# A change to a kernel

A Trainium2 kernel in raw Bass. Each change is traced through the code before it is run; then its result is given, and at the end why.

## The inputs

From the reference program:

~~~python
kernel_name = 'mk_audio_tower_d1_tok_audfeat256_r4_3b5fea'
~~~

The reference program's inputs, by name, type and shape:

~~~text
x: float32 [4, 750, 128]
L0_tok_kernel: float32 [3, 128, 64]
L0_tok_bias: float32 [64]
L0_tok_beta: float32 [64]
L0_tok_moving_mean: float32 [64]
L0_tok_moving_var: float32 [64]
L0_attn_Wqkv: float32 [64, 1536]
L0_attn_bqkv: float32 [1536]
L0_attn_W0: float32 [512, 64]
L0_attn_b0: float32 [64]
L0_ffn_w1s: float32 [255, 64]
L0_ffn_b1s: float32 [255]
L0_ffn_w2s: float32 [255, 64, 64]
L0_ffn_b2s: float32 [255, 64]
~~~

## The kernel

This version passes the check below. Parts that the changes do not touch are left out, as marked.

~~~python
from contextlib import ExitStack
import numpy as np
import concourse.bass as bass
from concourse import mybir
B, NIN, CIN = 4, 750, 128
TAPS, D = 3, 64
N = NIN - TAPS + 1
H = 8
NPAIR = H // 2
DEPTH = 8
NODES = 2 ** DEPTH - 1
LEAVES = 2 ** (DEPTH - 1)
P = 128
NT = -(-N // P)
START = [min(t * P, N - P) for t in range(NT)]
DUP = NT * P - N
# ... lines 17 to 22 stand in the diff
TT = B * NT
XP = 125
XB = NIN // XP
T = B * N
LN_GROUPS = (((0, 0), (0, 1), (0, 2), (1, 1), (1, 2), (1, 3)), ((0, 3), (0, 4), (0, 5), (1, 0), (1, 4), (1, 5)),
# ... lines 28 to 30 left out
PAD = 752
XW = T + 2
LN_GROUPS = (((0, 0), (0, 1), (0, 2), (1, 1), (1, 2), (1, 3)), ((0, 3), (0, 4), (0, 5), (1, 0), (1, 4), (1, 5)),
# ... lines 34 to 41 left out
C_ONE, C_W, C_H, C_ID = D, D + 1, D + 1 + DEPTH, 2 * D + 1 + DEPTH
RW = C_ID + 1
# ... lines 44 to 49 left out
def tower(nc, x, k_tok, bias, beta, mean, var, Wqkv, bqkv, W0, b0, w1s, b1s, w2s, b2s, rows, hbuf, out):
# ... lines 51 to 54 left out
    X = mybir.AxisListType.X
    ctx = ExitStack()
    with ctx:
        def sb(name, shape, dt=f32):
            return ctx.enter_context(nc.sbuf_tensor(name, shape, dt))
        def sem(name):
            return ctx.enter_context(nc.semaphore(name))
# ... lines 62 to 69 left out
        xhT = sb("xhT", [P, XW], f16)
        wq = sb("wq", [P, 2, 2 * H * D + H * D], f16)
        q32 = sb("q32", [P, 2, PAD])
        k32 = sb("k32", [P, 2, PAD])
        qk = sb("qk", [P, 3, PAD])
        va = sb("va", [P, 8 * PAD])
        xrow = sb("xrow", [P, TT, RW])
        xT2 = sb("xT2", [D + 1, NT * P])
        lm = sb("lm", [P, 2, NT, 256])
        L, M = lm[:, 0], lm[:, 1]
        ML = sb("ML", [P, NT, 256])
        gt = sb("gt", [P, NT, LEAVES])
        m7 = sb("m7", [P, TT, LEAVES], bf16)
        run = sb("run", [P, NT + 1, LEAVES], bf16)
        xin = lm[0:XP].rearrange("p a t n -> p (a t n)")[:, 0:B * XB * CIN].rearrange(
            "p (j c) -> p j c", c=CIN)
        xT = ML[:].rearrange("p t n -> p (t n)")[:, 0:B * NIN // 2].bitcast(bf16).rearrange("p (r n) -> p r n", r=B)
# ... lines 87 to 93 stand in the diff
        hn = m7[:].rearrange("p t n -> p (t n)").bitcast(f32).rearrange("p (b t d) -> p b t d", b=B, t=NT)
# ... lines 95 to 111 left out
        cb = sb("cb", [35, H * D], f16)
        pick = sb("pick", [35, 3, P], f16)
        w1n = sb("w1n", [P, 2, D])
        w1T = sb("w1T", [D + 1, 256])
        idf = sb("idf", [P, P])
        idb = sb("idb", [P, P], bf16)
        idh = sb("idh", [P, P], f16)
        tri = sb("tri", [P, P], bf16)
        tri_i = sb("tri_i", [P, P], bf16)
        ones = sb("ones", [P, P], bf16)
        sel = sb("sel", [P, 2])
        valid = sb("valid", [P, NT])
# ... lines 124 to 130 stand in the diff
        rank = sb("rank", [P, TT])
        leaf = sb("leaf", [P, TT])
# ... lines 133 to 152 left out
        yv = va[:, z0 + 2 * DEPTH * D:z0 + 4 * DEPTH * D].rearrange("p (r c) -> p r c", r=2)
        xsT = qk[:].rearrange("p j n -> p (j n)")[:, 0:3 * 512].rearrange("p (r c) -> p r c", r=3)
# ... lines 155 to 160 stand in the diff
        def banks(k):
            return k + 3 * max(0, k - ST_TILES)
        (s_par, s_w, s_bq, s_w0, s_w1, s_b1, s_tab, s_low, s_fill, s_id, s_segs, s_sego) = [
            sem(n) for n in ("params_in", "wqkv_in", "bq_in", "w0_in", "w1_in",
                             "b1_in", "table_in", "low_table_in", "rows_filled", "consts_ready", "own_slots_written",
                             "overflow_written")]
        (s_sgn, s_xtp, s_xtc, s_cv, s_h, s_hn, s_sum, s_rs, s_xn, s_hi, s_xhl, s_xhp, s_xhT, s_wh, s_wq, s_bnb, s_kq,
# ... lines 168 to 175 stand in the diff
        s_xin = [sem(f"x_in{b}") for b in range(B)]
        s_xsr = [sem(f"rows_in{r}") for r in range(NX)]
        s_outr = [sem(f"out_written{r}") for r in range(NO)]
        s_st = [sem(f"stacks_in{r}") for r in range(3)]
        (s_dd, s_ex, s_at, s_wyv, s_hy, s_h2, s_c2, s_ss2, s_xh2, s_ml, s_lg, s_m7, s_rk, s_gelu) = [sem(n) for n in (
            "diag_shifted", "diag_exp", "at_ready", "av_weighted", "av_added", "h2_sums", "ln2_squares", "ln2_sumsq",
            "xhat2_ready", "masked_logits", "path_logits", "leaf_masks", "ranks", "gelu_done")]
# ... lines 183 to 185 left out
        (s_b0, s_bnp, s_bn, s_bq8, s_z7, s_zl, s_xp, s_xc, s_y, s_yv, s_wy, s_sl, s_yo) = [sem(n) for n in (
            "b0_in", "bn_by_feature", "bn_ready", "q_bias_ready", "w7_zeros", "low_zeros", "xs_T", "xsT_copied", "y_ready", "y_moved", "weighted", "levels_summed", "rows_out")]
        vs, ps_, as_ = sem("vector_step"), sem("pool_step"), sem("scalar_step")
        def chain(engine, s):
            n = [0]
            def link(ins):
                n[0] += 1
                ins.then_inc(s, 1)
                engine.wait_ge(s, n[0])
# ... lines 195 to 240 stand in the diff
        freed.update({f: (s_fd, n + 1) for n, f in enumerate(by_dve)})
# ... lines 242 to 254 stand in the diff
            link(ops.tensor_scalar(gt[:, :, 0:LEAVES - 1], L[:, :, 0:LEAVES - 1], 0.0, None, ALU.is_gt))
            for lv in range(DEPTH - 1):
                n = 2 ** lv
                par_ = M[:, :, n - 1:2 * n - 1]
                kid = M[:, :, 2 * n - 1:4 * n - 1].rearrange("p t (n c) -> p t n c", c=2)
                link(ops.tensor_tensor(kid[:, :, :, 1], par_, gt[:, :, n - 1:2 * n - 1], ALU.mult))
                link(ops.tensor_tensor(kid[:, :, :, 0], par_, kid[:, :, :, 1], ALU.subtract))
        def leaf_masks(b, eng, ops, link):
            if b >= 1:
                eng.wait_ge(s_lg, b)
            ops.tensor_tensor(ML[:, :, 0:NODES], M[:, :, 0:NODES], L[:, :, 0:NODES], ALU.mult).then_inc(s_ml, 1)
            t0 = b * NT
            link(ops.tensor_tensor(m7[:, t0:t0 + NT, :], M[:, :, LEAVES - 1:NODES],
                                   valid[:].unsqueeze(2).to_broadcast([P, NT, LEAVES]), ALU.mult))
            if b >= 1:
                link(ops.tensor_tensor(run[:, 0, :], run[:, NT, :], ones[:], ALU.mult))
            for j in range(NT):
                link(ops.tensor_tensor(run[:, j + 1, :], run[:, j, :], m7[:, t0 + j, :], ALU.add))
            eng.sem_inc(s_m7, 1)
        block = ctx.enter_context(nc.Block())
        @block.sync
        def _(sp):
# ... lines 277 to 303 left out
            def h_in(b, groups):
# ... lines 305 to 307 left out
                for t in range(NT):
                    m = min(HALF, CLASS_N[CLASSES[t // 2]] - HALF * (t % 2))
                    r0 = b * N + TOKEN0[t]
                    sp.dma_start(xrow[0:m, b * NT + t, C_H:C_ID], hbuf[r0:r0 + 3 * m - 2:3, :]).then_inc(s_hr[b], 16)
            wv = w2s.rearrange("n d o -> d n o")
# ... lines 313 to 319 stand in the diff
                        sp.wait_ge(s_lo, 2 * w + 1)
                    dst = slice(half_ * D, (half_ + 1) * D)
# ... lines 322 to 341 left out
                if w == 5:
                    sp.dma_start(rows.rearrange("(t p) c -> p t c", p=P),
                                 zrow[:].unsqueeze(1).to_broadcast([P, F_TILES, RW])).then_inc(s_fill, 16)
                if w == 7:
                    sp.dma_start(w7[0:D, :].rearrange("p (n o) -> p n o", o=D),
                                 wv[:, LEAVES - 1:, :]).then_inc(s_tab, 16)
# ... lines 348 to 354 stand in the diff
                if src is bv:
                    sp.wait_ge(s_zl, 1)
                for e0, lvs in LOW:
                    m = 2 ** lvs[-1]
                    dst = tv[rows_, e0:e0 + m * len(lvs), :].rearrange("p (m s) o -> p m s o", s=len(lvs))
# ... lines 360 to 385 left out
        def _(pool):
# ... lines 387 to 471 left out
            def qk_prod(w):
# ... lines 473 to 476 left out
                gp.tensor_tensor(qk[:, w % 3, 0:N], q32[:, w % 2, 0:N], k32[:, w % 2, 0:N],
                                 ALU.mult).then_inc(s_prod, 1)
            def qk_lo(w):
# ... lines 480 to 495 stand in the diff
                link(gp.tensor_scalar(ln2[:, 2, :], ln2[:, 0, :], -1.0 / D, 0.0, ALU.mult, ALU.add))
                link(gp.tensor_tensor(cent[:, 0], xrow[:, bt, C_H:C_ID],
                                      ln2[:, 2, :].unsqueeze(2).to_broadcast([P, NT, D]), ALU.add))
                gp.tensor_tensor(sq[:], cent[:, 0], cent[:, 0], ALU.mult).then_inc(s_c2, 1)
            def ln2_rstd(b):
                pool.wait_ge(s_ss2, b + 1)
                link(gp.tensor_scalar(ln2[:, 2, :], ln2[:, 1, :], 1.0 / D, LN_EPS, ALU.mult, ALU.add))
                link(gp.tensor_tensor(ln2[:, 3, :], ln2[:, 2, :], half[:, 0:NT], ALU.pow))
# ... lines 504 to 511 left out
            def own_slots(b):
                if b == 0:
                    pool.wait_ge(s_fill, 16)
                pool.wait_ge(s_slot, b + 1)
                for t in range(b * NT, (b + 1) * NT):
                    scatter(t, slot, s_segs)
# ... lines 518 to 529 left out
            for u in range(NU + NPAIR):
                b, ph = u // NPAIR - 1, u % NPAIR
# ... lines 532 to 534 left out
                if u + AHEAD < NU:
# ... lines 536 to 564 stand in the diff
            link(gp.memset(xsT[D:P], 0.0))
            pool.sem_inc(s_zl, 1)
# ... lines 567 to 570 left out
            FIRST = 6
# ... lines 572 to 589 left out
        def _(pe):
# ... lines 591 to 598 stand in the diff
                xp = z[:, 0:384].bitcast(bf16).rearrange("p (j n) -> p j n", j=XB)
                for j in range(XB):
                    last = nc.tensor.transpose(xp[:, j, 0:XP], sgn[:, b * XB + j, :], idb[0:XP, 0:XP])
# ... lines 602 to 621 left out
            for n in range(2):
                last = mm(Z[3][:, 512 + n * D:512 + (n + 1) * D], bnp[:, n:n + 1].to_broadcast([D, P]), idf[0:D, 0:D],
                          start=True, stop=True)
# ... lines 625 to 651 stand in the diff
                    last = nc.tensor.transpose(z[0:D, h * D:(h + 1) * D], wst[0:D, g * H * D + h:(g + 1) * H * D:H],
                                               idf[0:D, 0:D])
                last.then_inc(s_full, 1)
            def v_times_w0(g):
# ... lines 656 to 658 left out
                for h in range(H):
                    last = mm(z[:, h * D:(h + 1) * D], wvT[:, h].rearrange("p a c -> p (a c)"), w0n[:, h, :],
                              start=True, stop=True)
                last.then_inc(s_full, 1)
            def v_bias_w0():
                z = take(("cb", 0))
                pe.wait_ge(s_bq, 32)
# ... lines 666 to 683 stand in the diff
                    last = mm(zt, pick[:, g, 0:XP], cb[:, js], start=False, stop=True)
                last.then_inc(s_full, 1)
            def w1_T():
                z = take(("w1", 0))
                pe.wait_ge(s_w1, 32)
# ... lines 689 to 734 stand in the diff
                    xhat_T(f[1], take(f)).then_inc(s_full, 1)
                elif kind == "cv":
                    conv(f[1], take(f)).then_inc(s_full, 1)
# ... lines 738 to 742 left out
                    v_bias_w0()
# ... lines 744 to 764 stand in the diff
                    if u < NU:
                        scores(u, i)
# ... lines 767 to 773 stand in the diff
            mm(U[:, 128:256], og[:].to_broadcast([P, P]), tri[:], start=True, stop=True)
            mm(U[:, 256:257], tri_i[:], og[:], start=True, stop=True).then_inc(s_pre, 1)
# ... lines 776 to 853 left out
        def _(act):
# ... lines 855 to 874 left out
            def xhat_copy(b, z):
                xp = z[:, 0:384].bitcast(f16)
                j = 0
                while j < NT:
                    xb, t = LN_GROUPS[b][j]
# ... lines 880 to 883 left out
                    c1 = min(c0 + n * P, START[-1]) if t < NT - 1 else N
# ... lines 885 to 907 stand in the diff
                act.wait_ge(*freed["cb", 0])
                act.wait_ge(s_id, 2)
                sc_.copy(cb[0:3, :], c32[:, 0, :]).then_inc(s_ch, 1)
            def v_bias_low():
                act.wait_ge(s_cl, 1)
# ... lines 913 to 927 stand in the diff
                elif kind == "wt":
                    if f[1]:
                        act.wait_ge(*full(("wm", f[1] - 1)))
                    sc_.copy(wvT, z[0:D, 0:H * D].rearrange("p (h c) -> p h c", h=H).unsqueeze(2).to_broadcast(
                        [D, H, 2, D])).then_inc(s_fa, 1)
                elif kind == "w1":
                    act.wait_ge(s_id, 2)
# ... lines 935 to 959 stand in the diff
                sc_.copy(mw[:, 0, g * H * D:(g + 1) * H * D], zone(("wm", g))[:, 0:H * D]).then_inc(s_mhi, 1)
            act.wait_ge(s_xtp, 1)
            x_copy(0, Z[0]).then_inc(s_xtc, 1)
# ... lines 963 to 968 left out
            w_hi(2)
# ... lines 970 to 979 stand in the diff
            take(("xh", 1))
            x_hi(2)
            for u in range(NU + NPAIR):
                for i in range(2 * NT):
                    if u < NU:
# ... lines 985 to 997 stand in the diff
            def path_weights(m):
# ... lines 999 to 1023 left out
        def _(dve):
# ... lines 1025 to 1034 left out
            def center(b, z):
# ... lines 1036 to 1049 left out
                link(v.tensor_tensor(sq[:], c, c, ALU.mult))
                link(v.tensor_reduce(l[:, 1, :], sq[:], X, ALU.add))
# ... lines 1052 to 1058 stand in the diff
            def normalise(b):
                l = ln1[:, b % 2]
# ... lines 1061 to 1086 left out
            center(2, zone(("cv", 2)))
# ... lines 1088 to 1122 stand in the diff
                dve.wait_ge(s_mhi, g + 1)
# ... lines 1124 to 1136 stand in the diff
                dve.wait_ge(s_rk, b + 1)
                static_slots(b)
            def take(f):
                kind = f[0]
                if kind == "cv":
                    center(f[1], zone(f))
                elif kind == "wm":
# ... lines 1144 to 1155 stand in the diff
                dve.wait_ge(s_c2, b + 1)
                v.tensor_reduce(ln2[:, 1, :], sq[:], X, ALU.add).then_inc(s_ss2, 1)
            def ln2_last():
                bt = slice((B - 1) * NT, TT)
# ... lines 1160 to 1179 left out
            def path_logits(b):
                dve.wait_ge(s_ml, b + 1)
                for lv in range(DEPTH):
                    n = 2 ** lv
                    last = v.tensor_reduce(lg[:, b * NT:(b + 1) * NT, lv], ML[:, :, n - 1:2 * n - 1], X, ALU.add)
                last.then_inc(s_lg, 1)
                dve.wait_ge(s_lg, b + 1)
            for u in range(NU + NPAIR):
                b, ph = u // NPAIR - 1, u % NPAIR
                for i in range(2 * NT):
                    if u < NU:
# ... lines 1191 to 1218 stand in the diff
            link(v.tensor_scalar(ogi[:, 1:2], ogi[:, 0:1], 5, None, ALU.arith_shift_right))
# ... lines 1220 to 1283 left out
def kernel(**inputs):
# ... lines 1285 to 1289 left out
    for name in _INS:
        a = np.ascontiguousarray(inputs[name])
        arrays[f"in_{name}"] = a
        args.append(nc.dram_tensor(f"in_{name}", a.shape, _mybir.dt.from_np(a.dtype), kind="ExternalInput").ap())
# ... lines 1294 to 1299 left out
~~~

## The check

Each version is built for the chip and then run in the instruction-level simulator with its race detector on. The run must end, and the outputs must be finite and agree with the reference within bounds. A version can fail by a data race, a semaphore race, a deadlock, NaN or inf, wrong values, a read of memory that it has not written, or a refusal by the build. The simulator fills memory that was never written with NaN and refuses most reads of bytes that still belong to an earlier tile.

## Change 1, to the kernel above

~~~diff
--- before.py
+++ after.py
@@ -17,6 +17,8 @@
 CLASSES = (1, 2, 0)
 CLASS_N = {0: 250, 1: 249, 2: 249}
 CLASS_AT = {1: 0, 2: 249, 0: 498}
+PSUM_AT = {1: 0, 2: 249, 0: 512}
+PARTS = {1: (1, 2), 2: (0,)}
 HALF = 125
 KST = [CLASS_AT[c] + HALF * h for c in CLASSES for h in range(2)]
 TOKEN0 = [3 * HALF * h + c for c in CLASSES for h in range(2)]
@@ -87,7 +89,7 @@
         o_mw, o_pr, o_wv, o_end = 3 * H * D, 6 * H * D, 6 * H * D + 2 * NT * P, 8 * H * D + 2 * NT * P
         wst = va[:, 0:o_mw]
         mw = va[:, o_mw:o_pr].bitcast(f16).rearrange("p (a n) -> p a n", a=2)
-        prod = va[:, o_pr:o_wv].rearrange("p (r t a o) -> p r t a o", r=2, t=NT, a=2)
+        prod = va[:, o_pr:o_wv].rearrange("p (r n) -> p r n", r=2)
         wvT = va[0:D, o_wv:o_end].rearrange("p (h a c) -> p h a c", h=H, a=2)
         sgn = qk[0:XP].rearrange("p j n -> p (j n)")[:, 0:B * XB * CIN // 2].bitcast(bf16).rearrange(
             "p (j c) -> p j c", c=CIN)
@@ -124,7 +126,7 @@
         dup_out = sb("dup_out", [P, NT])
         nm = sb("nm", [P, 4, 2 * NT])
         sm = sb("sm", [P, 4, 2 * NT])
-        at = sb("at", [P, 4, 2 * NT])
+        at = sb("at", [P, 8, 2 * NT])
         ln1 = sb("ln1", [P, 2, 4, NT])
         ln2 = sb("ln2", [P, 4, NT])
         lg = sb("lg", [P, TT, DEPTH])
@@ -155,6 +157,7 @@
         NO = 12
         yo = lm[:].rearrange("p a t n -> p (a t n)")[:, 0:NO * D].rearrange("p (r c) -> p r c", r=NO)
         Z = [ctx.enter_context(nc.psum_tensor(f"Z{i}", [P, 1024], f32)) for i in range(4)]
+        E = [Z[3][:, 0:512], Z[3][:, 512:1024]]
         NY = 6
         def y_bank(n):
             return Z[1 + n // 2 % 3][:, 512 * (n % 2):512 * (n % 2) + 512]
@@ -168,8 +171,8 @@
          s_hb) = [sem(n) for n in (
             "signs", "x_blocks_T", "x_blocks_copied", "conv_done", "bn_scaled", "h_ready", "ln_sums", "ln_rstd", "ln_x",
             "x_hi", "x_lo", "xhat_T", "xhat_copied", "wq_hi", "wq_split", "bn_rows", "kq_ready", "h_plus_b0")]
-        (s_full, s_fa, s_fd, s_max, s_qc, s_kc, s_lo, s_prod, s_mhi, s_ch, s_cl, s_cb) = [sem(n) for n in (
-            "psum_filled", "psum_freed_by_act", "psum_freed_by_dve", "maxima", "qk_hi_q", "qk_hi_k", "qk_lo", "qk_prod",
+        (s_full, s_fa, s_fd, s_score, s_exp, s_first, s_pf, s_max, s_qc, s_kc, s_lo, s_prod, s_mhi, s_ch, s_cl, s_cb) = [sem(n) for n in (
+            "bank_filled", "bank_freed_by_act", "bank_freed_by_dve", "scores", "exps", "first_qk_out", "first_qk", "maxima", "qk_hi_q", "qk_hi_k", "qk_lo", "qk_prod",
             "vw0_hi", "bias_row_hi", "bias_row_lo", "bias_rows")]
         s_hw = [sem(f"h_rows_written{g}") for g in range(B)]
         s_hr = [sem(f"h_rows_in{b}") for b in range(B)]
@@ -195,46 +198,52 @@
             return link
         NU = B * NPAIR
         AHEAD = 2
-        FIRST = [("q", 0), ("k", 0), ("q", 1), ("k", 1), ("xb", 2), ("xb", 3), ("xh", 1), ("cv", 2)]
+        LASTB = NU - NPAIR
+        FIRST = [("xb", 2), ("xb", 3), ("xh", 1), ("cv", 2)]
         def fills(u, i):
             b, ph = u // NPAIR - 1, u % NPAIR
             f = []
-            if 1 <= u <= NU and i == 0:
-                f.append(("d", u - 1))
-            if u + AHEAD < NU and i in (1, 3):
-                f.append(("qk"[i // 2], u + AHEAD))
-            f += {(0, 4): [("xh", 2)], (0, 5): [("cv", 3)], (0, 7): [("wt", 0)], (0, 9): [("wm", 0)],
-                  (0, 11): [("wt", 1)], (1, 2): [("wm", 1)], (1, 4): [("xh", 3)], (1, 5): [("wt", 2)],
-                  (1, 7): [("wm", 2)], (1, 9): [("cb", 0)], (1, 11): [("w1", 0)], (2, 5): [("y", 0)],
-                  (2, 9): [("y", 1)]}.get((u, i), [])
-            if 3 <= u <= NU and i == 5:
-                f.append(("y", u - 1))
-            if b >= 0 and ph == 2:
-                f += {5: [("t", b)], 8: [("l", b, 0)], 10: [("l", b, 1)]}.get(i, [])
-            if b >= 1 and (ph == 3 if b < B - 1 else ph == 1) and i == 7:
-                f.append(("r", b - 1))
-            if b == B - 1 and ph == 3 and i == 11:
-                f.append(("r", b))
+            if 1 <= u <= NU and i < 3:
+                f.append(("d", u - 1, i))
+            if u + AHEAD < NU and 3 <= i <= 6:
+                f.append(("q" if i < 5 else "k", u + AHEAD, 2 - i % 2))
+            f += {(0, 1): [("wt", 0)], (0, 7): [("wm", 0)], (0, 8): [("xh", 2)], (0, 9): [("cv", 3)],
+                  (0, 11): [("wt", 1)], (1, 7): [("wm", 1)], (1, 8): [("xh", 3)], (1, 9): [("wt", 2)],
+                  (1, 11): [("wm", 2)], (2, 7): [("cb", 0)], (2, 9): [("w1", 0)]}.get((u, i), [])
+            if 0 <= b < B - 1 and ph < 2 and i in (7, 9, 11):
+                f.append(("yt", b, 3 * ph + (i - 7) // 2))
+            if u == NU - 2 and i in (7, 8, 10, 11):
+                f.append(("yp", LASTB + i // 10, (0, 1)[i in (8, 11)]))
+            if NU - 1 <= u <= NU and i in (7, 9):
+                f.append(("yp", u - 1, (i - 7) // 2))
+            if 0 <= b < B - 1 and ph == 3:
+                f += {7: [("t", b, 0)], 8: [("t", b, 1)], 9: [("l", b, 0)], 10: [("l", b, 1)], 11: [("l", b, 2)]}.get(i, [])
+            if 1 <= b and ph == 2 and i in (7, 9):
+                f.append(("r", b - 1, (i - 7) // 2))
+            if b == B - 1 and ph == 1:
+                f += {7: [("t", b, 0)], 8: [("t", b, 1)], 9: [("l", b, 0)], 10: [("l", b, 1)], 11: [("l", b, 2)]}.get(i, [])
+            if b == B - 1 and ph == 3 and i in (7, 9):
+                f.append(("r", b, (i - 7) // 2))
             return f
+        def whole(f):
+            return f if f[0] != "d" else f[:2]
+        def jobs(u, i):
+            return [whole(f) for f in fills(u, i) if f[0] != "d" or f[2] == 2]
         BY_ACT = ("q", "k", "xb", "xh", "wt", "cb", "w1", "t", "l")
         def act_takes(u, i):
             u, i = (u, i + 1) if i < 2 * NT - 1 else (u + 1, 0)
-            return [f for f in fills(u, i) if f[0] in BY_ACT]
+            return [f for f in jobs(u, i) if f[0] in BY_ACT]
         def dve_takes(u, i):
             u, i = (u, i - 1) if i else (u - 1, 2 * NT - 1)
-            return [f for f in fills(u, i) if f[0] not in BY_ACT] if u >= 0 else []
+            return [f for f in jobs(u, i) if f[0] not in BY_ACT] if u >= 0 else []
         STEPS = [(u, i) for u in range(NU + NPAIR) for i in range(2 * NT)]
         order, freed = list(FIRST), {}
         by_act = [f for f in FIRST if f[0] in BY_ACT]
         by_dve = [f for f in FIRST if f[0] not in BY_ACT]
         for u, i in STEPS:
-            if u < NU:
-                order.append(("s", u, i))
-                by_act.append(("s", u, i))
-            order += fills(u, i)
+            order += jobs(u, i)
             by_act += act_takes(u, i)
             by_dve += dve_takes(u, i)
-        by_dve.append(("r", B - 1))
         number = {f: n for n, f in enumerate(order)}
         assert sorted(by_act + by_dve, key=str) == sorted(order, key=str)
         freed.update({f: (s_fa, n + 1) for n, f in enumerate(by_act)})
@@ -242,13 +251,15 @@
         def full(f):
             return s_full, number[f] + 1
         def zone(f):
-            return Z[(number[f] + 3) % 4]
+            return E[number[f] % 2]
+        def evacuated(kind, w):
+            return freed[kind, w, 2] if w >= 2 else (s_first, 2 * w + "qk".index(kind) + 1)
         def xhat_ready(n):
             return freed["xh", n - 1] if n > 1 else (s_xhT, 1)
         def v_tile(b, t):
             return divmod(2 * T + b * N + TOKEN0[t], 3)
         def path_masks(b, eng, ops, link):
-            eng.wait_ge(*freed["l", b, 1])
+            eng.wait_ge(*freed["l", b, 2])
             if b >= 1:
                 eng.wait_ge(s_rk, b)
             link(ops.memset(M[:, :, 0:1], 1.0))
@@ -313,7 +324,7 @@
             for w in range(NU):
                 r, c = w % 3, w % 2
                 if w >= 3:
-                    sp.wait_ge(*full(("s", w - 3, 2 * NT - 1)))
+                    sp.wait_ge(s_score, 2 * NT * (w - 2))
                 sp.wait_ge(s_qc, w + 1)
                 for half_ in range(2):
                     if half_:
@@ -348,7 +359,7 @@
                     sp.wait_ge(s_z7, 1)
                     sp.dma_start(w7[D:D + 1, :].rearrange("p (n o) -> p n o", o=D),
                                  b2s[LEAVES - 1:, :].unsqueeze(0)).then_inc(s_tab, 16)
-            sp.wait_ge(*full(("s", NU - 1, 2 * NT - 1)))
+            sp.wait_ge(s_score, 2 * NT * NU)
             tv = wlow.rearrange("p (e o) -> p e o", o=D)
             bv = b2s.unsqueeze(0)
             for rows_, src in ((slice(0, D), wv), (slice(D, D + 1), bv)):
@@ -480,16 +491,25 @@
                 part_lo("q", w)
                 part_lo("k", w)
                 qk_prod(w)
-            def add_heads(w):
-                b = w // NPAIR
-                pool.wait_ge(s_wyv, w + 1)
-                if w % NPAIR == 0:
+            def add_heads(b, t):
+                k = NT * b + t
+                pool.wait_ge(s_wyv, k + 1)
+                if t == 0:
                     pool.wait_ge(s_hb, b + 1)
-                hv = xrow[0:XP, b * NT:(b + 1) * NT, C_H:C_ID]
-                pw = prod[0:XP, w % 2]
+                hv = xrow[0:XP, k, C_H:C_ID]
+                pw = prod[0:XP, k % 2, 0:8 * D]
+                for n in (4 * D, 2 * D, D):
+                    link(gp.tensor_tensor(pw[:, 0:n], pw[:, 0:n], pw[:, n:2 * n], ALU.add))
+                gp.tensor_tensor(hv, hv, pw[:, 0:D], ALU.add).then_inc(s_hy, 1)
+            def add_pair(w):
+                pool.wait_ge(s_wyv, NT * (B - 1) + 2 * (w - LASTB) + 2)
+                if w == LASTB:
+                    pool.wait_ge(s_hb, B)
+                hv = xrow[0:XP, TT - NT:TT, C_H:C_ID]
+                pw = prod[0:XP, w % 2].rearrange("p (t a o) -> p t a o", t=NT, a=2)
                 link(gp.tensor_tensor(hv, hv, pw[:, :, 0, :], ALU.add))
                 gp.tensor_tensor(hv, hv, pw[:, :, 1, :], ALU.add).then_inc(s_hy, 1)
-                pool.wait_ge(s_hy, w + 1)
+                pool.wait_ge(s_hy, NT * (B - 1) + w - LASTB + 1)
             def ln2_squares(b):
                 pool.wait_ge(s_h2, b + 1)
                 bt = slice(b * NT, (b + 1) * NT)
@@ -536,29 +556,32 @@
                     qk_lo(u + AHEAD)
                 if u == 1:
                     token_numbers()
-                if u == 2:
+                if u == 3:
                     h_bias(0)
                     h_bias(1)
                     h_bias(2)
                     h_bias(3)
-                    add_heads(0)
-                    add_heads(1)
-                if 3 <= u < NU:
-                    add_heads(u - 1)
-                if 0 <= b < B - 1 and ph == 3:
-                    path_masks(b, pool, gp, link)
-                if 1 <= b and ph == 0:
-                    leaf_masks(b - 1, pool, gp, link)
-                if b >= 2 and ph == 0:
-                    own_slots(b - 2)
-                if 0 <= b < B - 1 and ph == 1:
+                if 0 <= b < B - 1 and ph < 2:
+                    for t in range(3 * ph, 3 * ph + 3):
+                        add_heads(b, t)
+                if u == NU - 2:
+                    add_pair(LASTB)
+                if NU - 2 <= u < NU:
+                    add_pair(u - 1)
+                if 0 <= b < B - 1 and ph == 2:
                     ln2_squares(b)
                     ln2_rstd(b)
                     ln2_x(b)
-                if b == B - 1 and ph == 1:
-                    ln2_rstd(b)
+                if 1 <= b and ph == 0:
+                    path_masks(b - 1, pool, gp, link)
+                if 1 <= b and ph == 1:
+                    leaf_masks(b - 1, pool, gp, link)
+                if b >= 2 and ph == 3:
+                    own_slots(b - 2)
+                if u == NU:
+                    ln2_rstd(B - 1)
                     pool.sem_inc(s_rs2, 1)
-            pool.wait_ge(*full(("s", NU - 1, 2 * NT - 1)))
+            pool.wait_ge(s_score, 2 * NT * NU)
             link(gp.memset(wlow[D:P, :], 0.0))
             pool.sem_inc(s_zl, 1)
             pool.wait_ge(*full(("d", NU - 1)))
@@ -591,8 +614,8 @@
             mm = nc.tensor.matmul
             pe.wait_ge(s_id, 1)
             def take(f):
-                if number[f] >= 4:
-                    pe.wait_ge(*freed[order[number[f] - 4]])
+                if number[f] >= 2:
+                    pe.wait_ge(*freed[order[number[f] - 2]])
                 return zone(f)
             def x_blocks(b, z):
                 pe.wait_ge(s_sgn, b + 1)
@@ -625,27 +648,27 @@
             last.then_inc(s_bnb, 1)
             conv(1, Z[1][:, 512:1024]).then_inc(s_cv, 1)
             xhat_T(0, Z[2]).then_inc(s_xhp, 1)
-            def project(kind, w):
+            def project(kind, w, part, z):
                 b, j = divmod(w, NPAIR)
-                z = take((kind, w))
                 pe.wait_ge(*xhat_ready(GROUPS_FOR[kind][b]))
                 base = "qkv".index(kind) * T + b * N
-                for c in CLASSES:
+                for c in PARTS[part]:
                     r0, g = divmod(base + c, 3)
-                    at0, n = CLASS_AT[c], CLASS_N[c]
-                    cuts = [(at0, 512), (512, at0 + n)] if at0 < 512 < at0 + n else [(at0, at0 + n)]
                     for a in range(2):
-                        for e0, e1 in cuts:
-                            last = mm(z[:, e0:e1], wq[:, a, g * H * D + j * P:g * H * D + (j + 1) * P],
-                                      xhT[:, r0 + e0 - at0:r0 + e1 - at0], start=(a == 0), stop=(a == 1))
-                last.then_inc(s_full, 1)
-            def diagonal(w):
-                z = take(("d", w))
-                pe.wait_ge(s_prod, w + 1)
-                for t in range(NT):
+                        last = mm(z[:, PSUM_AT[c] % 512:PSUM_AT[c] % 512 + CLASS_N[c]],
+                                  wq[:, a, g * H * D + j * P:g * H * D + (j + 1) * P],
+                                  xhT[:, r0:r0 + CLASS_N[c]], start=(a == 0), stop=(a == 1))
+                return last
+            def diagonal(w, n):
+                if n == 0:
+                    take(("d", w))
+                    pe.wait_ge(s_prod, w + 1)
+                z = zone(("d", w))
+                for t in range(2 * n, 2 * n + 2):
                     last = mm(z[0:XP, t:t + NT + 1:NT], qk[:, w % 3, KST[t]:KST[t] + XP], sel[:],
                               start=True, stop=True)
-                last.then_inc(s_full, 1)
+                if n == 2:
+                    last.then_inc(s_full, 1)
             def v_weights_T(g):
                 z = take(("wt", g))
                 for h in range(H):
@@ -666,18 +689,24 @@
                 for h in range(H):
                     last = mm(z[0:3, h * D:(h + 1) * D], bqn[0:D, :, h], w0n[:, h, :], start=True, stop=True)
                 last.then_inc(s_full, 1)
-            def heads_out(w):
-                b, j = divmod(w, NPAIR)
-                z = take(("y", w))
-                if w == 0:
+            def heads_out(b, t):
+                z = take(("yt", b, t))
+                if b == 0 and t == 0:
                     pe.wait_ge(*freed["wm", 2])
                     pe.wait_ge(s_cb, 1)
                     pe.wait_ge(s_id, 2)
                 pe.wait_ge(*xhat_ready(GROUPS_FOR["v"][b]))
+                r0, g = v_tile(b, t)
+                for a in range(2):
+                    mm(z[0:XP, :], xhT[:, r0:r0 + XP], mw[:, a, g * H * D:(g + 1) * H * D], start=(a == 0), stop=False)
+                mm(z[0:XP, :], pick[:, g, 0:XP], cb[:], start=False, stop=True).then_inc(s_full, 1)
+            def pair_out(w, n):
+                b, j = divmod(w, NPAIR)
+                z = take(("yp", w, n))
                 js = slice(j * P, (j + 1) * P)
-                for t in range(NT):
+                for t in range(4 * n, min(4 * n + 4, NT)):
                     r0, g = v_tile(b, t)
-                    zt = z[0:XP, t * P:(t + 1) * P]
+                    zt = z[0:XP, t % 4 * P:(t % 4 + 1) * P]
                     for a in range(2):
                         mm(zt, xhT[:, r0:r0 + XP], mw[:, a, g * H * D + j * P:g * H * D + (j + 1) * P],
                            start=(a == 0), stop=False)
@@ -689,46 +718,53 @@
                 nc.tensor.transpose(z[0:D, 0:P], w1n[:, 0, :], idf[:])
                 nc.tensor.transpose(z[0:D, P:NODES], w1n[0:NODES - P, 1, :],
                                     idf[0:NODES - P, 0:NODES - P]).then_inc(s_full, 1)
-            def x2_T(b):
-                z = take(("t", b))
+            def x2_T(b, n):
+                z = take(("t", b, n))
                 pe.wait_ge(s_xh2, b + 1)
-                for t in range(NT):
-                    last = nc.tensor.transpose(z[0:D + 1, t * P:(t + 1) * P], xrow[:, b * NT + t, 0:D + 1], idf[:])
+                for t in range(3):
+                    last = nc.tensor.transpose(z[0:D + 1, t * P:(t + 1) * P], xrow[:, b * NT + 3 * n + t, 0:D + 1], idf[:])
                 last.then_inc(s_full, 1)
             def logits(b, n):
                 z = take(("l", b, n))
                 if n == 0:
                     pe.wait_ge(s_b1, 16)
-                    pe.wait_ge(*freed["t", b])
-                for t in range(3):
-                    last = mm(z[:, t * 256:(t + 1) * 256], xT2[:, (3 * n + t) * P:(3 * n + t + 1) * P], w1T[:],
+                    pe.wait_ge(*freed["t", b, 1])
+                for t in range(2):
+                    last = mm(z[:, t * 256:(t + 1) * 256], xT2[:, (2 * n + t) * P:(2 * n + t + 1) * P], w1T[:],
                               start=True, stop=True)
                 last.then_inc(s_full, 1)
-            def ranks(b):
-                z = take(("r", b))
+            def ranks(b, n):
+                z = take(("r", b, n))
                 pe.wait_ge(s_m7, b + 1)
-                for t in range(NT):
-                    mm(z[:, t * P:(t + 1) * P], tri[:], m7[:, b * NT + t, :], start=True, stop=False)
-                    last = mm(z[:, t * P:(t + 1) * P], ones[:], run[:, t, :], start=False, stop=True)
+                for t in range(3):
+                    mm(z[:, t * P:(t + 1) * P], tri[:], m7[:, b * NT + 3 * n + t, :], start=True, stop=False)
+                    last = mm(z[:, t * P:(t + 1) * P], ones[:], run[:, 3 * n + t, :], start=False, stop=True)
                 last.then_inc(s_full, 1)
             def scores(u, i):
                 hd, t = divmod(i, NT)
-                z = take(("s", u, i))
+                n = 2 * NT * u + i
+                z = Z[n % 3]
+                if n >= 3:
+                    pe.wait_ge(s_exp, n - 2)
+                else:
+                    pe.wait_ge(s_first, n + 2)
                 if i == 0:
                     pe.wait_ge(s_st[u % 3], 16 * 8 * (u // 3 + 1))
                 for a in range(2):
                     for c0, c1 in ((0, 512), (512, N)):
                         last = mm(z[0:XP, c0:c1], kst[:, u % 3, a, hd, KST[t]:KST[t] + XP],
                                   qst[:, u % 3, hd, c0:c1], start=(a == 0), stop=(a == 1))
-                last.then_inc(s_full, 1)
+                last.then_inc(s_score, 1)
             def fill(f):
                 kind = f[0]
                 if kind in "qk":
-                    project(*f)
+                    project(*f, take(f)).then_inc(s_full, 1)
                 elif kind == "d":
-                    diagonal(f[1])
-                elif kind == "y":
-                    heads_out(f[1])
+                    diagonal(f[1], f[2])
+                elif kind == "yt":
+                    heads_out(f[1], f[2])
+                elif kind == "yp":
+                    pair_out(f[1], f[2])
                 elif kind == "xb":
                     x_blocks(f[1], take(f)).then_inc(s_full, 1)
                 elif kind == "xh":
@@ -744,21 +780,25 @@
                 elif kind == "w1":
                     w1_T()
                 elif kind == "t":
-                    x2_T(f[1])
+                    x2_T(f[1], f[2])
                 elif kind == "l":
                     logits(f[1], f[2])
                 else:
-                    ranks(f[1])
+                    ranks(f[1], f[2])
+            def first_project(kind, w, z):
+                project(kind, w, 1, z[:, 0:512])
+                project(kind, w, 2, z[:, 512:1024]).then_inc(s_pf, 1)
             pe.wait_ge(s_bn, 1)
             pe.wait_ge(s_wq, 3)
-            project("q", 0)
+            first_project("q", 0, Z[3])
             pe.wait_ge(s_xtc, 2)
-            project("k", 0)
+            first_project("k", 0, Z[0])
             pe.wait_ge(s_h, 2)
-            project("q", 1)
+            first_project("q", 1, Z[1])
             pe.wait_ge(s_xhT, 1)
-            project("k", 1)
-            for f in FIRST[4:]:
+            first_project("k", 1, Z[2])
+            pe.wait_ge(s_first, 1)
+            for f in FIRST:
                 fill(f)
             for u in range(NU + NPAIR):
                 for i in range(2 * NT):
@@ -767,7 +807,7 @@
                     for f in fills(u, i):
                         fill(f)
             pe.wait_ge(s_m7, B)
-            pe.wait_ge(*freed["r", B - 1])
+            pe.wait_ge(*freed["r", B - 1, 1])
             U = Z[3]
             mm(U[:, 0:1], run[:, NT, :], ones[:, 0:1], start=True, stop=True).then_inc(s_cnt, 1)
             pe.wait_ge(s_og, 1)
@@ -885,23 +925,23 @@
                     last = sc_.copy(xhT[:, xb * N + c0:xb * N + c1], xp[:, j * P:j * P + c1 - c0])
                     j += n
                 return last
-            def qk_out(kind, w):
+            def qk_out(kind, w, part, z):
                 b, j = divmod(w, NPAIR)
-                if w == 0:
-                    act.wait_ge(s_bq8, 1)
-                act.wait_ge(*full((kind, w)))
-                if w >= 2:
+                if w >= 2 and part == 1:
                     act.wait_ge(s_prod, w - 1)
-                z = zone((kind, w))
                 dst = {"q": q32, "k": k32}[kind][:, w % 2]
                 base = "qkv".index(kind) * T + b * N
-                for c in CLASSES:
+                for c in PARTS[part]:
                     g = (base + c) % 3
                     bv = (bq8 if kind == "q" else bq)[:, g * NPAIR + j:g * NPAIR + j + 1]
-                    cs = slice(CLASS_AT[c], CLASS_AT[c] + CLASS_N[c])
-                    last = sc_.activation(dst[:, cs], z[:, cs], ACT.Identity, bias=bv,
+                    last = sc_.activation(dst[:, CLASS_AT[c]:CLASS_AT[c] + CLASS_N[c]],
+                                          z[:, PSUM_AT[c] % 512:PSUM_AT[c] % 512 + CLASS_N[c]], ACT.Identity, bias=bv,
                                           scale=D ** -0.5 if kind == "q" else 1.0)
-                last.then_inc(s_fa, 1)
+                return last
+            def first_out(kind, w, z):
+                act.wait_ge(s_pf, 2 * w + "qk".index(kind) + 1)
+                qk_out(kind, w, 1, z[:, 0:512])
+                qk_out(kind, w, 2, z[:, 512:1024]).then_inc(s_first, 1)
             def v_bias_rows():
                 act.wait_ge(*full(("cb", 0)))
                 sc_.copy(c32[:, 0, :], zone(("cb", 0))[0:3, 0:H * D]).then_inc(s_fa, 1)
@@ -913,15 +953,14 @@
                 sc_.copy(cb[32:35, :], c32[:, 1, :]).then_inc(s_cb, 1)
             def take(f):
                 kind = f[0]
-                if kind in "qk":
-                    qk_out(*f)
-                    return
                 if kind == "cb":
                     v_bias_rows()
                     return
                 act.wait_ge(*full(f))
                 z = zone(f)
-                if kind == "xb":
+                if kind in "qk":
+                    qk_out(*f, z).then_inc(s_fa, 1)
+                elif kind == "xb":
                     x_copy(f[1], z).then_inc(s_fa, 1)
                 elif kind == "xh":
                     xhat_copy(f[1], z).then_inc(s_fa, 1)
@@ -935,25 +974,26 @@
                     sc_.mul(w1T[0:D, NODES:256], idf[0:D, 0:1], 0.0)
                     sc_.copy(w1T[0:D, 0:NODES], z[0:D, 0:NODES]).then_inc(s_fa, 1)
                 elif kind == "t":
-                    if f[1]:
-                        act.wait_ge(*full(("l", f[1] - 1, 1)))
-                    sc_.copy(xT2[:], z[0:D + 1, 0:NT * P]).then_inc(s_fa, 1)
+                    _, b, n = f
+                    if b and n == 0:
+                        act.wait_ge(*full(("l", b - 1, 2)))
+                    sc_.copy(xT2[:, 384 * n:384 * n + 384], z[0:D + 1, 0:384]).then_inc(s_fa, 1)
                 else:
                     _, b, n = f
                     if b >= 1 and n == 0:
                         act.wait_ge(s_m7, b)
-                    sc_.copy(L[:, 3 * n:3 * n + 3, :].rearrange("p t n -> p (t n)"), z[:, 0:768]).then_inc(s_fa, 1)
+                    sc_.copy(L[:, 2 * n:2 * n + 2, :].rearrange("p t n -> p (t n)"), z).then_inc(s_fa, 1)
             def exps(u, i):
                 n = 2 * NT * u + i
                 act.wait_ge(s_max, n + 1)
                 if i == 0 and u >= 4:
                     act.wait_ge(s_at, u - 3)
-                z = zone(("s", u, i))[0:XP, 0:N]
+                z = Z[n % 3][0:XP, 0:N]
                 sc_.activation(z, z, ACT.Exp, bias=nm[0:XP, u % 4, i:i + 1],
-                               accum_out=sm[0:XP, u % 4, i:i + 1]).then_inc(s_fa, 1)
+                               accum_out=sm[0:XP, u % 4, i:i + 1]).then_inc(s_exp, 1)
             def diag_exp(w):
                 act.wait_ge(s_dd, w + 1)
-                av = at[0:XP, w % 4]
+                av = at[0:XP, w % 8]
                 sc_.activation(av, av, ACT.Exp).then_inc(s_ex, 1)
             def vw0_hi(g):
                 act.wait_ge(*full(("wm", g)))
@@ -970,10 +1010,11 @@
             x_hi(0)
             act.wait_ge(s_xhp, 1)
             xhat_copy(0, Z[2]).then_inc(s_xhT, 1)
-            take(("q", 0))
-            take(("k", 0))
-            take(("q", 1))
-            take(("k", 1))
+            act.wait_ge(s_bq8, 1)
+            first_out("q", 0, Z[3])
+            first_out("k", 0, Z[0])
+            first_out("q", 1, Z[1])
+            first_out("k", 1, Z[2])
             take(("xb", 2))
             take(("xb", 3))
             x_hi(1)
@@ -985,13 +1026,13 @@
                         exps(u, i)
                     for f in act_takes(u, i):
                         take(f)
-                    if (u, i) in ((0, 9), (1, 2), (1, 7)):
-                        vw0_hi({0: 0, 2: 1, 7: 2}[i] if u else 0)
-                    if (u, i) == (1, 0):
+                    if (u, i) in ((0, 7), (1, 7), (1, 11)):
+                        vw0_hi(u + i // 11)
+                    if (u, i) == (1, 4):
                         x_hi(3)
-                    if (u, i) == (1, 11):
+                    if (u, i) == (2, 9):
                         v_bias_low()
-                    if 1 <= u <= NU and i == 2:
+                    if 1 <= u <= NU and i == 4:
                         diag_exp(u - 1)
             act.wait_ge(s_zl, 2)
             sc_.activation(warm[:], half[0:1, 0:1], ACT.Gelu)
@@ -1052,7 +1093,7 @@
                 v.tensor_scalar(l[:, 2, :], l[:, 1, :], 1.0 / D, LN_EPS, ALU.mult, ALU.add).then_inc(s_sum, 1)
             def hi_cast(kind, w):
                 n = "qk".index(kind)
-                dve.wait_ge(*freed[kind, w])
+                dve.wait_ge(*evacuated(kind, w))
                 if w >= 2:
                     dve.wait_ge(s_st[(w - 2) % 3], 16 * 8 * ((w - 2) // 3 + 1))
                 v.tensor_copy(hl[:, w % 2, n, 0, 0:N], (q32, k32)[n][:, w % 2, 0:N]).then_inc((s_qc, s_kc)[n], 1)
@@ -1088,35 +1129,53 @@
             normalise(2)
             def maxima(u, i):
                 n = 2 * NT * u + i
-                dve.wait_ge(*full(("s", u, i)))
-                v.tensor_reduce(nm[0:XP, u % 4, i:i + 1], zone(("s", u, i))[0:XP, 0:N], X, ALU.max,
+                dve.wait_ge(s_score, n + 1)
+                v.tensor_reduce(nm[0:XP, u % 4, i:i + 1], Z[n % 3][0:XP, 0:N], X, ALU.max,
                                 negate=True).then_inc(s_max, 1)
             def diag_shift(w):
                 dve.wait_ge(s_max, 2 * NT * (w + 1))
                 dve.wait_ge(*full(("d", w)))
-                v.tensor_tensor(at[0:XP, w % 4], zone(("d", w))[0:XP, 0:2 * NT], nm[0:XP, w % 4],
+                v.tensor_tensor(at[0:XP, w % 8], zone(("d", w))[0:XP, 0:2 * NT], nm[0:XP, w % 4],
                                 ALU.add).then_inc(s_dd, 1)
                 dve.wait_ge(s_dd, w + 1)
                 dve.sem_inc(s_fd, 1)
             def diag_weights(w):
-                dve.wait_ge(*freed["s", w, 2 * NT - 1])
+                dve.wait_ge(s_exp, 2 * NT * (w + 1))
                 link(v.reciprocal(sm[0:XP, w % 4], sm[0:XP, w % 4]))
                 dve.wait_ge(s_ex, w + 1)
-                v.tensor_tensor(at[0:XP, w % 4], at[0:XP, w % 4], sm[0:XP, w % 4], ALU.mult).then_inc(s_at, 1)
-            def weigh_heads(w):
+                v.tensor_tensor(at[0:XP, w % 8], at[0:XP, w % 8], sm[0:XP, w % 4], ALU.mult).then_inc(s_at, 1)
+            def weigh_heads(b, t):
+                k = NT * b + t
+                dve.wait_ge(s_at, NPAIR * (b + 1))
+                dve.wait_ge(*full(("yt", b, t)))
+                if k >= 2:
+                    dve.wait_ge(s_hy, k - 1)
+                w0 = NPAIR * b % 8
+                av = at[0:XP, w0:w0 + NPAIR, :].rearrange("p j (a t) -> p t j a", a=2)[:, t].unsqueeze(3).to_broadcast(
+                    [XP, NPAIR, 2, D])
+                v.tensor_tensor(prod[0:XP, k % 2, 0:8 * D].rearrange("p (j a o) -> p j a o", j=NPAIR, a=2),
+                                zone(("yt", b, t))[0:XP].rearrange("p (j a o) -> p j a o", j=NPAIR, a=2),
+                                av, ALU.mult).then_inc(s_wyv, 1)
+                dve.wait_ge(s_wyv, k + 1)
+                dve.sem_inc(s_fd, 1)
+            def weigh_pair(w, n):
+                k = NT * (B - 1) + 2 * (w - LASTB) + n
                 dve.wait_ge(s_at, w + 1)
-                dve.wait_ge(*full(("y", w)))
-                if w >= 2:
-                    dve.wait_ge(s_hy, w - 1)
-                av = at[0:XP, w % 4].rearrange("p (a t) -> p t a", a=2).unsqueeze(3).to_broadcast([XP, NT, 2, D])
-                v.tensor_tensor(prod[0:XP, w % 2], zone(("y", w))[0:XP, 0:NT * P].rearrange(
-                    "p (t a o) -> p t a o", t=NT, a=2), av, ALU.mult).then_inc(s_wyv, 1)
-                dve.wait_ge(s_wyv, w + 1)
+                dve.wait_ge(*full(("yp", w, n)))
+                if n == 0:
+                    dve.wait_ge(s_hy, NT * (B - 1) + max(0, w - LASTB - 1))
+                ts = slice(4 * n, min(4 * n + 4, NT))
+                m = ts.stop - ts.start
+                av = at[0:XP, w % 8].rearrange("p (a t) -> p t a", a=2)[:, ts].unsqueeze(3).to_broadcast([XP, m, 2, D])
+                v.tensor_tensor(prod[0:XP, w % 2].rearrange("p (t a o) -> p t a o", t=NT, a=2)[:, ts],
+                                zone(("yp", w, n))[0:XP, 0:m * P].rearrange("p (t a o) -> p t a o", t=m, a=2),
+                                av, ALU.mult).then_inc(s_wyv, 1)
+                dve.wait_ge(s_wyv, k + 1)
                 dve.sem_inc(s_fd, 1)
             def last_heads(w):
                 hv = xrow[0:XP, TT - NT:TT, C_H:C_ID]
-                pw = prod[0:XP, w % 2]
-                dve.wait_ge(s_hy, w)
+                pw = prod[0:XP, w % 2].rearrange("p (t a o) -> p t a o", t=NT, a=2)
+                dve.wait_ge(s_hy, NT * (B - 1) + w - LASTB)
                 link(v.tensor_tensor(hv, hv, pw[:, :, 0, :], ALU.add))
                 v.tensor_tensor(hv, hv, pw[:, :, 1, :], ALU.add).then_inc(s_hy, 1)
             def vw0_lo(g):
@@ -1124,13 +1183,16 @@
                 gs = slice(g * H * D, (g + 1) * H * D)
                 v.tensor_tensor(mw[:, 1, gs], zone(("wm", g))[:, 0:H * D], mw[:, 0, gs],
                                 ALU.subtract).then_inc(s_fd, 1)
-            def ranks(b):
+            def ranks(b, n):
                 bt = slice(b * NT, (b + 1) * NT)
-                dve.wait_ge(*full(("r", b)))
+                t0 = b * NT + 3 * n
+                dve.wait_ge(*full(("r", b, n)))
                 rm = gt[:]
-                link(v.tensor_tensor(rm, zone(("r", b))[:, 0:NT * P].rearrange("p (t n) -> p t n", t=NT), m7[:, bt, :],
-                                     ALU.mult))
+                link(v.tensor_tensor(rm[:, 3 * n:3 * n + 3], zone(("r", b, n))[:, 0:384].rearrange("p (t n) -> p t n", t=3),
+                                     m7[:, t0:t0 + 3, :], ALU.mult))
                 dve.sem_inc(s_fd, 1)
+                if n == 0:
+                    return
                 v.tensor_reduce(rank[:, bt], rm, X, ALU.add).then_inc(s_rk, 1)
                 if b < B - 1:
                     path_logits(b)
@@ -1144,12 +1206,14 @@
                     vw0_lo(f[1])
                 elif kind == "d":
                     diag_shift(f[1])
-                elif kind == "y":
-                    weigh_heads(f[1])
+                elif kind == "yt":
+                    weigh_heads(f[1], f[2])
+                elif kind == "yp":
+                    weigh_pair(f[1], f[2])
                 else:
-                    ranks(f[1])
+                    ranks(f[1], f[2])
             def ln2_sums(b):
-                dve.wait_ge(s_hy, NPAIR * (b + 1))
+                dve.wait_ge(s_hy, NT * (b + 1) if b < B - 1 else NT * b + NPAIR)
                 bt = slice(b * NT, (b + 1) * NT)
                 v.tensor_reduce(ln2[:, 0, :], xrow[:, bt, C_H:C_ID], X, ALU.add).then_inc(s_h2, 1)
             def ln2_sumsq(b):
@@ -1191,28 +1255,27 @@
                         maxima(u, i)
                     for f in dve_takes(u, i):
                         take(f)
-                    if (u, i) == (1, 1):
+                    if (u, i) == (1, 3):
                         normalise(3)
-                    if (u, i) == (1, 11):
+                    if (u, i) == (2, 9):
                         dve.wait_ge(s_ch, 1)
                         v.tensor_tensor(c32[:, 1, :], c32[:, 0, :], cb[0:3, :], ALU.subtract).then_inc(s_cl, 1)
-                    if 1 <= u <= NU and i == 4:
+                    if 1 <= u <= NU and i == 5:
                         diag_weights(u - 1)
-                    if u + AHEAD < NU and i in (3, 5):
-                        hi_cast("qk"[i // 4], u + AHEAD)
-                    if u == NU and i == 6:
+                    if u + AHEAD < NU and i in (6, 9):
+                        hi_cast("qk"[i // 9], u + AHEAD)
+                    if 0 <= b < B - 1 and ph == 2 and i == 2:
+                        ln2_sums(b)
+                    if 0 <= b < B - 1 and ph == 3 and i == 0:
+                        ln2_sumsq(b)
+                    if u == NU and i == 10:
                         last_heads(NU - 1)
-                    if b >= 0 and ph == (1 if b < B - 1 else 0) and i == (1 if b < B - 1 else 7):
-                        ln2_sums(b)
-                    if 0 <= b < B - 1 and ph == 2 and i == 2:
-                        ln2_sumsq(b)
-                    if b == B - 1 and ph == 1 and i == 1:
+                        ln2_sums(B - 1)
                         ln2_last()
-                    if b == B - 1 and ph == 3 and i == 10:
+                    if b == B - 1 and ph == 3 and i == 7:
                         path_masks(b, dve, v, link)
                         leaf_masks(b, dve, v, link)
                         path_logits(b)
-            take(("r", B - 1))
             U = Z[3]
             dve.wait_ge(s_cnt, 1)
             link(v.tensor_scalar(ogi[:, 0:1], U[:, 0:1], -1.0, float(G - 1), ALU.add, ALU.max))
~~~

### Trace

1. Hunks in order.
- Constants: `PSUM_AT`, `PARTS`. Views: `prod` becomes `[P, 2, 768]`; `at` grows to 8 slots; `E` is the two banks of Z[3].
- Semaphores: `s_score`, `s_exp`, `s_first`, `s_pf` added.
- `fills`/`jobs`/`act_takes`/`dve_takes`, `number`, `freed`, `zone` (two one-bank zones).
- SP waits move to `s_score`.
- Pool: `add_heads(b, t)`, `add_pair`, new schedule for masks, slots, LN2.
- PE: `take` depth 2, split `project`, `diagonal`, `heads_out`, `pair_out`, `x2_T`, `logits`, `ranks`; scores on Z[0..2].
- ACT: `first_out`, new `take`, `exps`, `at` modulo 8.
- DVE: `maxima`, `weigh_heads`, `weigh_pair`, `ranks`, `ln2_sums`, new step positions.

2. Bank fit. `PARTS[1]` puts class 1 at 0..248 and class 2 at 249..497; `PARTS[2]` puts class 0 at 512 % 512 = 0..249. Each fits 512 columns. "yt" is 8*64 = 512 columns; "yp" 4*128 = 512, then 2*128; "t" and "r" 384; "l" 512; "xb" 6*128 bf16 = 384 fp32; "wt", "wm", "cb" 512. `conv` is unseen; it formerly ran also at `Z[1][:, 512:1024]`, so one bank suffices. The fit closes.

3. Is every order entry freed once? `jobs` lists "d" only at n == 2, so ("d", w) gets its number at i = 2, while PE's `take` runs at n == 0, i = 0. Between i = 0 and i = 2, `fills` for i = 1 includes (0,1): ("wt",0), but u = 0 has no "d". For u >= 1, i < 3 holds only "d". Number is therefore consistent. In diagonal, `take(("d", w))` waits for freed[order[number-2]], correct.

4. First projections. q0 uses Z[3], k0 Z[0], q1 Z[1], k1 Z[2]. Scores n = 0 uses Z[0] and waits `s_first >= 2` (k0 out), n = 1 waits 3 (q1), n = 2 waits 4 (k1). `first_out` increments only after part 2, and the four run in order. FIRST fills use E after `s_first >= 1`; take for numbers 0 and 1 has no other wait. Z[3] earlier held `bnb` at 512..640, read before `s_bn`; PE waits `s_bn`. Z[0] held x_copy, guarded by `s_xtc >= 2`; the order of Z[1] and Z[2] use follows the retained waits. Is conv(1) read by `center` before q1 overwrites Z[1]? `pe.wait_ge(s_h, 2)` stands there. Closed. `evacuated("q",0)` = (s_first, 1), ("k",0) = 2, ("q",1) = 3, ("k",1) = 4: matches.

5. Bank reuse for FIRST: xb2 at E0, xb3 at E1, xh1 at E0 awaits freed xb2, cv2 at E1 awaits freed xb3. ACT order: xb2, xb3, x_hi(1), xh1. DVE `center(2, zone(cv 2))` is retained, with unseen increments of `s_fd` as before. xh1 needs `x_hi(1)`, done before by ACT. Closed.

6. Early fillers, u = 0. i = 1 wt0; i = 3,4 q2 parts 1,2; 5,6 k2; 7 wm0; 8 xh2; 9 cv3; 11 wt1. ACT takes wt0 at i = 0 (act_takes looks one ahead), after exps(0,0). Could ACT's early take deadlock? ACT at step i waits for the fill at i+1. PE at i+1 first issues scores(i+1), needing s_exp >= n-2, i.e. exp of step i-2, done. Then the fill needs the bank of two jobs back. wm0 (number +2 after k2 part 1) waits for its release at ACT step 4; fine. xh2 at i = 8 is taken by ACT at i = 7 and needs k2 part 2, freed at ACT step 5. cv3 at 9 needs wm0 freed by DVE: DVE takes wm0 at i = 8 through `vw0_lo`, which waits `s_mhi`; ACT's `vw0_hi(0)` is at (0,7), after take(xh2) in the same step. xh2 on PE needs no wm0 release (two back is k2 part 2), so ACT proceeds. PE cv3 waits DVE step 8; maxima(8) needs scores 8; fine. wt1 at i = 11 needs xh2 freed. k's parts at i = 5,6 alternate E banks. Closed.

7. xh3 at (1,8) needs x_hi(3) by ACT at (1,4), which needs normalise(3) on DVE at (1,3), which needs cv3, taken by DVE at (0,10). ACT at (1,4) waits DVE step (1,3); DVE there first runs maxima(1,3), needing scores only, and dve_takes of i = 2, "d" 0, diag_shift, which waits full d and s_max. Fine. `take(wt, 1)` on ACT at (0,10) waits full wm0; satisfied. wm1 at (1,7): ACT vw0_hi(1) at (1,7): u + 7//11 = 1; DVE at (1,8). wt2 at (1,9) awaits wm1's release: order at u = 1 is 3,4,5,6 q3/k3, 7 wm1, 8 xh3, 9 wt2, 11 wm2. Two before wt2 is wm1, freed at DVE step (1,8). ACT takes wt2 at (1,8) and does not block vw0_hi(1), issued at (1,7) after take(xh3). DVE (1,8) maxima needs scores 8, issued before fill xh3. Fine. wm2 at 11: vw0_hi(1 + 11//11) = 2 at (1,11); PE wm2 issued at 11. ACT wait at (1,11) needs PE's fill 11, which needs xh3 freed. At (1,11) act_takes gives u = 2, i = 0: only "d", not ACT. DVE takes wm2 at (2,0). Closed.

8. cb and w1, u = 2: cb at i = 7, taken by ACT at 6; DVE frees none. w1 at 9, taken at 8. `v_bias_low` at (2,9) waits `s_cl`, produced by DVE at (2,9), which waits `s_ch` from ACT's take cb. Fine. `prod`: mw is va's part, prod distinct from mw, size 2*768 as before.

9. Heads. For b = 0, fills at u = 4 (ph 0): i 7,9,11 give t 0,1,2; u = 5 t 3,4,5. DVE takes at i 8, 10, and (next u, 0). weigh waits s_at >= 4(b+1): diag_weights(3) at (4,5). Pool `add_heads` at u = 4 after qk_lo(6). Pool's wait on `s_wyv` and DVE's on `s_hy >= k-1`. k = 2 needs add_heads(0,0), on Pool at u = 4 after `qk_lo(6)`, whose hi_cast runs at DVE (4,6) and (4,9): before (5,0). qk_prod needs ACT k part at (4,5). Fine. t = 0,1 need no wait for b = 0; for b = 1, k = 6 needs s_hy >= 5, done. `add_heads` link: does the last add read pw after linked tree? yes. Does the next add_heads or ln2 wait s_hy? xrow slots differ per t; ln2_sums(b) waits s_hy >= 6(b+1). DVE's at-slot reuse: w % 8, w0 = 4b % 8; diag_shift(w) writes slot of w-8; w = 8 at u = 9; weigh for b = 0 ended by (6,0) on DVE. Same engine and finished through s_wyv. Closed.

10. Pool at u = 6 (ph 2) `ln2_squares(0)` waits s_h2: DVE ln2_sums at (6,2). s_ss2: DVE ln2_sumsq(0) at (7,0), which waits s_c2. Pool meanwhile in u = 6 has finished qk_lo(8), needing DVE (6,9). Then Pool ln2_rstd waits DVE (7,0). t at (7,7) waits s_xh2; Pool has no later dependency. Fine. Path masks at u = 8 (ph 0, b-1 = 0) after qk_lo(10), wait freed l(0,2): ACT (7,10). leaf_masks at u = 9. ranks(0) fills: b = 1, ph = 2, u = 10, i 7, 9. Own_slots(b-2) at ph 3 waits s_slot: for b = 2, u = 15.

11. `path_masks` writes gt; DVE ranks uses gt as `rm`; path_masks(b) waits s_rk >= b. For b = 1 at u = 12, ranks(0) at (10,10). DVE ranks(0) then `path_logits(0)`, waiting s_ml >= 1 from leaf_masks(0) at u = 9. ML is overwritten by leaf_masks(1), which waits s_lg >= 1. Closed. gt written by n = 0's mult: n = 0 is linked and n = 1 likewise.

12. L overwrite: ACT "l" (b,0) waits s_m7 >= b. l(1) at u = 11, i 9; leaf_masks(0) at u = 9. L, M alias xin; ok as before. For b = B-1 = 3, t at u = 17 (b = u//4-1 = 3, ph 1), needs s_m7 >= 3: leaf_masks(2) on Pool at b = 3, ph = 1, u = 17, after path_masks(2) at u = 16. Pool at u = 16 (NU) also runs `ln2_rstd(3)` last, after path_masks(2). That waits s_ss2 >= 4; DVE: at (16,10) last_heads, ln2_sums(3), `ln2_last()`, which must produce it. `last_heads(15)` waits s_hy >= 18+15-12 = 21: add_pair(12),(13),(14) give 19, 20, 21. ln2_sums(3) waits 18+4 = 22, from last_heads. Good.

13. Pair schedule. u = 14: yp(12,0) at 7, yp(12,1) at 8, yp(13,0) at 10, (13,1) at 11: LASTB + i//10. u = 15: yp(14,·) at 7, 9; u = 16: yp(15,·). At u = 14, b = 2, ph = 2, so ("r",1,0/1) also at i 7, 9. Order: i 7 yp then r; 8 yp; 9 r; 10, 11 yp. i 3..6: u+2 = 16, none. DVE takes at step 8: yp(12,0), r(1,0); at 9 yp(12,1); 10 r(1,1); 11 yp(13,0); (15,0) yp(13,1). PE r(1,0) needs s_m7 >= 2: leaf_masks(1) by Pool at u = 13. weigh_pair waits s_hy >= 18 + max(0, w-13): for w = 14, 19; w = 15, 20. For w = 12, 18 adds: batch 2 heads at u = 12, 13. s_at >= 13 for w = 12: diag_weights(12) at (13,5); w = 13 at (14,5). `add_pair(12)` waits s_wyv >= 18+2 = 20. add_pair(13) also at u = 14; its wait 22 needs DVE (15,0). Then Pool's ph = 2 `ln2_squares(2)` comes after add_pair at u = 14: ln2_sums(2) at (14,2). DVE ln2_sumsq(2) at (15,0), which waits s_c2 >= 3 from Pool ln2_squares(2). In the DVE step (15,0) dve_takes run yp(13,1) first, then ln2_sumsq. Pool needs that yp(13,1), done before. No cycle. l/t(2) at u = 15: i 7..11, with yp(14) at 7, 9.

14. r(1,·) at DVE writes gt: path_masks(2) on Pool at u = 16 waits s_rk >= 2. r(2) at b = 3, ph = 2, u = 18; leaf_masks(2) u = 17. DVE path_masks(3) at (19,7) waits s_rk >= 3, from DVE (18,10), and freed l(3,2), at ACT (17,10). leaf_masks(3) by DVE waits s_lg 3. r(3) at u = 19, i = 7, 9: PE waits s_m7 >= 4, increments at DVE (19,7). DVE takes r(3,0) at (19,8). PE's fill at 7 precedes nothing DVE needs. `own_slots(1)` on Pool at (19), s_slot by static_slots(1). DVE `ranks(b,1)` with s_rk. After the loop DVE reads U = Z[3].

15. ACT t at b = 3: `full(("l", 2, 2))`. u = 17 fills' t(3,0) at i = 7 needs s_xh2 >= 4 and xrow. `ln2_last` on DVE; `s_rs2` from Pool u = 16, before leaf_masks(2) at u = 17 and after path_masks(2), which waits only for l(2,2), ACT (15,10), and s_rk. DVE blocks in ln2_last at (16,10) while Pool does path_masks(2); Pool needs nothing from DVE. ACT and PE proceed. Closed.

16. Collision inside Z[n % 3]: `exps` reads and writes after s_max; PE rewrites after s_exp n-2. `diag_weights(w)` waits s_exp 12(w+1), covering sm; sm slot u%4 reuse is guarded by `s_at >= u-3`. nm slot u % 4 reuse: maxima(u) versus diag_shift(u-4), same engine and finished through s_dd, and exps(u-4), done, ordered through the scores chain. `at` on Pool no.

17. q32/k32 reuse: `part == 1` waits s_prod w-1; part 2 follows in order on ACT. qk[w%3] reuse by qk_prod(w) versus diagonal(w-3): unseen qk_prod lines. qk_prod(u+2) at u versus diagonal(u-1) at PE steps (u,0..2). The printed hi_cast for w = u+2 waits `evacuated`, whose ACT copy follows PE's project, issued at i = 3..6, after diagonal(u-1) at i <= 2; PE matmuls complete in program order. A race detector needs that as a chain: PE full → ACT → DVE → Pool holds.

18. PE semaphore `freed["yt",…]` counts on s_fd: `center`, diag, weigh, ranks each add one in by_dve order; `vw0_lo` too. Within one DVE step, maxima comes first, then takes. Order equals by_dve. At (14,8) order yp, r matches jobs order. `last` for xhT readiness: xhat_ready(n) freed xh. `project(q,2)` at (0,3) uses GROUPS for b = 0. q for w = 4 at u = 2 needs maybe xh 2, 3, done by (1,7).

19. Forecast: no fault traced. The riskiest access is the two-bank ring shared by all fills, closed by `pe.wait_ge(*freed[order[number[f] - 2]])` with ACT and DVE orders matching `by_act` and `by_dve`; unseen `h_bias` and `ln2_last` remain. `h_bias` moving to u = 3 still precedes `add_heads(0, 0)` at u = 4, so `s_hb` is met. A pass is expected.

Verdict before the run: it passes the check (chance of passing: 73 in 100).

### Result

The version passed the check.

## Why change 1 passed

A near version deadlocked:

~~~text
DeadlockException: Deadlock detected!
simulate(): machine quiescent with 52 timeline(s) still parked — deadlock:
  core 0 I-10366: parked on SemWait { wait: SyncWait { sync_type: semaphore, id: 183, ant_name: Some("av_added"), wait_mode: sem_ge_imm, wait_value: Some(18), wait_reg: None }, receive_overhead_ns: 7 }
  core 0 I-301: parked on SemWait { wait: SyncWait { sync_type: semaphore, id: 140, ant_name: Some("qk_lo"), wait_mode: sem_ge_imm, wait_value: Some(32), wait_reg: None }, receive_overhead_ns: 0 }
[cut]
~~~

From that version to this one:

~~~diff
--- before.py
+++ after.py
@@ -213,5 +213,7 @@
             if 0 <= b < B - 1 and ph < 2 and i in (7, 9, 11):
                 f.append(("yt", b, 3 * ph + (i - 7) // 2))
-            if LASTB < u <= NU and i in (7, 9):
+            if u == NU - 2 and i in (7, 8, 10, 11):
+                f.append(("yp", LASTB + i // 10, (0, 1)[i in (8, 11)]))
+            if NU - 1 <= u <= NU and i in (7, 9):
                 f.append(("yp", u - 1, (i - 7) // 2))
             if 0 <= b < B - 1 and ph == 3:
@@ -563,5 +565,7 @@
                     for t in range(3 * ph, 3 * ph + 3):
                         add_heads(b, t)
-                if LASTB < u < NU:
+                if u == NU - 2:
+                    add_pair(LASTB)
+                if NU - 2 <= u < NU:
                     add_pair(u - 1)
                 if 0 <= b < B - 1 and ph == 2:
~~~

The place most easily broken is the hand-over from whole-tile heads to the last batch's pairs. `weigh_pair(12, 0)` waits `s_hy >= 18`. Those are the 3 × 6 `add_heads` increments, and the last ones need `weigh_heads(2, 3..5)` on the same in-order Vector queue.

In the near version `if LASTB < u <= NU and i in (7, 9)` put ("yp",12,0) at (13,7), beside ("yt",2,3). Vector reached it at (13,8), ahead of ("yt",2,4) at (13,10) and ("yt",2,5) at (14,0). At most 16 adds could finish, so the wait for 18 never ended. The message names this wait: "av_added", value 18. The other printed waits for that value, in `ln2_sums(2)` and `weigh_pair(13, 0)`, stand behind it on the Vector queue. The second parked wait, "qk_lo" 32, is likely a consequence: `hi_cast("k", 15)` sits at (13,9), behind the blocked instruction.

`if u == NU - 2 and i in (7, 8, 10, 11)` moves pair 12 from u = 13 to u = 14; pair 13 was already at u = 14 and moves from i = 7, 9 to i = 10, 11. Vector takes ("yt",2,5) at (14,0) and ("yp",12,0) at (14,8), so all 18 increments can come first. Pool follows with `add_pair(LASTB)` and `add_pair(u - 1)` at u = 14, after `add_heads(2, 3..5)` at u = 13. The deciding rule comes from the code: a wait must not precede, on its own queue, work that its increments need.

On a chip. No chip run of this version is shown, and a pass in the simulator leaves that open.

The trace in hindsight. The forecast was right. Step 13 decided it: "For w = 12, 18 adds: batch 2 heads at u = 12, 13", with yp(12,0) taken later, at (14,8).

Step 12, "t at u = 17 ... needs s_m7 >= 3": the "t" branch waits `full(("l", b - 1, 2))`; `s_m7` is awaited by "l" at n == 0.

Step 15, "Pool needs nothing from DVE": `path_masks(2)` waits `s_rk >= 2`, which Vector increments at (14,10), before it blocks; the order still holds.

Step 19 calls the two-bank ring riskiest; the near run broke at the `s_hy` order.

Steps 5, 17 and 19 rest partly on left-out lines (`center`, `qk_prod`, `h_bias`, `ln2_last`). The pass settles those doubts for the simulator only.

To carry over. When work is rescheduled on an in-order engine, check for each count it waits on that every job of that same engine in an increment's producer chain is issued before the wait.
